# A change to a kernel

A Trainium2 kernel in raw Bass. Each change is traced through the code before it is run; then its result is given, and at the end why.

## The inputs

From the reference program:

~~~python
kernel_name = 'mk_perceiver_d4_seqx_r8_930c6c'
~~~

The reference program's inputs, by name, type and shape:

~~~text
x: float32 [32, 32, 128]
ctx_1024: float32 [32, 257, 128]
mask_SxS2_bk0: bool [32, 257]
L0_xattn_Wq_w: float32 [128, 128]
L0_xattn_Wq_b: float32 [128]
L0_xattn_Wkv_w: float32 [8, 128, 32]
L0_xattn_Wkv_b: float32 [8, 32]
L0_xattn_Wo_w: float32 [128, 128]
L0_xattn_Wo_b: float32 [128]
L0_attn_qkv_w: float32 [128, 384]
L0_attn_qkv_b: float32 [384]
L0_attn_out_w: float32 [128, 128]
L0_attn_out_b: float32 [128]
L0_ffn_rhs: float32 [128, 128]
L1_xattn_Wq: float32 [128, 128]
L1_xattn_Wkv: float32 [128, 256]
L1_attn_Wqk: float32 [128, 128]
L1_attn_bqk: float32 [128]
L1_attn_gamma: float32 [2, 128]
L1_attn_beta: float32 [2, 128]
L1_attn_Wv: float32 [128, 128]
L1_attn_bv: float32 [128]
L1_attn_rel_emb: float32 [32, 1]
L1_ffn_ln1_w: float32 [128]
L1_ffn_ln1_b: float32 [128]
L1_ffn_q_w: float32 [128, 128]
L1_ffn_q_b: float32 [128]
L1_ffn_k_w: float32 [128, 128]
L1_ffn_k_b: float32 [128]
L1_ffn_v_w: float32 [128, 128]
L1_ffn_v_b: float32 [128]
L1_ffn_o_w: float32 [128, 128]
L1_ffn_o_b: float32 [128]
L1_ffn_ln2_w: float32 [128]
L1_ffn_ln2_b: float32 [128]
L1_ffn_router_w: float32 [128, 16]
L1_ffn_fc1_w: float32 [16, 128, 512]
L1_ffn_fc1_b: float32 [16, 512]
L1_ffn_fc2_w: float32 [16, 512, 128]
L1_ffn_fc2_b: float32 [16, 128]
L2_xattn_W_ih: float32 [512, 256]
L2_xattn_W_hh: float32 [512, 128]
L2_xattn_b_ih: float32 [512]
L2_xattn_b_hh: float32 [512]
L2_xattn_Wq: float32 [128, 128]
L2_xattn_Wout: float32 [128, 256]
L2_xattn_b_out: float32 [128]
L2_attn_W_kv_down: float32 [128, 128]
L2_attn_W_k_up: float32 [128, 128]
L2_attn_W_v_up: float32 [128, 128]
L2_attn_W_q: float32 [128, 128]
L2_attn_W_q_rope: float32 [128, 32]
L2_attn_W_k_rope: float32 [128, 32]
L2_attn_W_o: float32 [128, 128]
L2_ffn_wq: float32 [128, 128]
L2_ffn_bq: float32 [128]
L2_ffn_wk: float32 [128, 128]
L2_ffn_bk: float32 [128]
L2_ffn_wv: float32 [128, 128]
L2_ffn_bv: float32 [128]
L2_ffn_wo: float32 [128, 128]
L2_ffn_bo: float32 [128]
L2_ffn_ln1_g: float32 [128]
L2_ffn_ln1_b: float32 [128]
L2_ffn_ln2_g: float32 [128]
L2_ffn_ln2_b: float32 [128]
L2_ffn_wr: float32 [128, 8]
L2_ffn_w1: float32 [8, 128, 512]
L2_ffn_b1: float32 [8, 512]
L2_ffn_w2: float32 [8, 512, 128]
L2_ffn_b2: float32 [8, 128]
L3_xattn_Wq: float32 [128, 128]
L3_xattn_bq: float32 [128]
L3_xattn_Wk: float32 [128, 128]
L3_xattn_bk: float32 [128]
L3_xattn_Wv: float32 [128, 128]
L3_xattn_bv: float32 [128]
L3_attn_Wq: float32 [128, 128]
L3_attn_Wk: float32 [128, 128]
L3_attn_Wv: float32 [128, 128]
L3_attn_Wo: float32 [128, 128]
L3_ffn_gate: float32 [128, 8]
L3_ffn_W1: float32 [8, 128, 256]
L3_ffn_b1: float32 [8, 256]
L3_ffn_W2: float32 [8, 256, 128]
L3_ffn_b2: float32 [8, 128]
~~~

## The kernel

This version passes the check below. Parts that the changes do not touch are left out, as marked.

~~~python
from contextlib import ExitStack
import numpy as np
import concourse.bass as bass
from concourse import mybir
F32 = mybir.dt.float32
BF16 = mybir.dt.bfloat16
ALU = mybir.AluOpType
ACT = mybir.ActivationFunctionType
AX = mybir.AxisListType
P = 128
D = 128
BATCH = 32
SEQ = 32
KEYS = 257
TOKENS = BATCH * SEQ
TILES = TOKENS // P
PER_TILE = P // SEQ
# ... lines 18 to 167 left out
    def w(self, name):
        a, b = self.wcols[name]
        return self.W[:, a:b]
    def c(self, name):
        a, b = self.ccols[name]
        return self.C[:, a:b]
# ... lines 174 to 181 left out
def keep_busy(env, n, bank=7):
    for _ in range(n):
        env.nc.tensor.matmul(env.bank(bank), env.c("ident"), env.C[:, 0:BANK], start=True, stop=True)
def stay_busy(env, n, bank):
    for _ in range(n):
        env.nc.tensor.matmul(env.bank(bank), env.same_place[:, :], env.C[:, 0:BANK // 2].bitcast(BF16), start=True, stop=True)
def over(ap, axis, shape):
    return ap.unsqueeze(axis).broadcast_to(shape)
def norm_transpose(env, src, turned, keep=None, scale=None, shift=None, onward=None):
# ... lines 191 to 260 left out
        self.env, self.ctxT = env, ctxT
# ... lines 262 to 281 left out
        nc, PS = self.env.nc, self.env.PS
# ... lines 283 to 292 left out
        nc, PS = self.env.nc, self.env.PS
# ... lines 294 to 298 left out
class ContextKeys:
    def __init__(self, env, stack, ctxT, weight, done, ready):
        self.env, self.ctxT, self.weight, self.done, self.ready = env, ctxT, weight, done, ready
        self.all = env.sb(stack, "keysT", [P, BATCH, KEYS])
    def on_tensor(self, pe, first, n, banks):
        nc = self.env.nc
        for i in range(n):
            if i >= len(banks):
                pe.wait_ge(self.ready, first + i - len(banks) + 1)
            nc.tensor.matmul(self.env.PS[:, banks[i % len(banks)], 0:KEYS], self.env.w(self.weight),
                             self.ctxT[:, first + i, :], start=True, stop=True).then_inc(self.done, 1)
# ... lines 310 to 315 left out
HALVES = ((0, 1, 2, 3), (4, 5, 6, 7))
LAST_ALONE = ((0, 1, 2, 3), (4, 5, 6), (7,))
class Norm:
    def __init__(self, env, stack, src, turned=None, z=None, scale=None, shift=None, onward=None, plain=None,
                 pieces=HALVES, banks=(0, 1, 2, 3), busy=None, meanwhile=None):
        self.env, self.src, self.turned, self.plain = env, src, turned, plain
        self.scale, self.shift, self.onward = scale, shift, onward
        self.pieces, self.banks, self.busy, self.meanwhile = pieces, banks, busy, meanwhile
# ... lines 324 to 379 left out
        nc, PS = self.env.nc, self.env.PS
# ... lines 381 to 396 left out
        nc, PS = self.env.nc, self.env.PS
# ... lines 398 to 413 left out
def self_attention(env, layer, R, qsrc, kvsrc, scale, onto, causal=False, biases=True, rope=None, qk_rope=False,
# ... lines 415 to 420 left out
    PS = env.PS
    SCORES, TURNED, SUMS = ((0, 1), (2, 3)), (4, 5), (6, 7)
    UNITS = 2 * GROUPS
    with ExitStack() as s:
# ... lines 425 to 436 left out
        if rope or qk_rope:
            rot = env.sb(s, "rot", [P, nb, SEQ])
            rot2 = env.sb(s, "rot2", [P, nb, SEQ])
        if rope:
            krot = [env.sb(s, f"k_rotated{g}", [P, nb, SEQ]) for g in halves]
        if qk_rope:
            qr = [env.sb(s, f"q_rope{g}", [P, BANK]) for g in halves]
            kr = [env.sb(s, f"k_rope{g}", [P, nb, SEQ]) for g in halves]
        names = ("kb_spread", "k_projected", "q_projected", "q_ready", "k_rotated", "keys_ready", "qr_projected",
                 "qr_ready", "kr_projected", "kr_ready", "v_projected", "act_values", "dve_values",
                 "scored", "shifted", "exped", "turned", "probsT_ready",
                 "weighed", "att_ready", "att_turned", "attT_ready", "out_projected", "added")
        S = {n: env.sem(s, n) for n in names}
# ... lines 450 to 456 left out
        if rope:
            K, Q = ((4, 5), (4, 5)), ((2, 3), (4, 5))
        elif qk_rope:
# ... lines 460 to 463 left out
        act_batches, dve_batches = ((0, 1, 2), (3,)) if rope or qk_rope else ((0, 1), (2, 3))
        with nc.Block() as block:
            @block.tensor
            def _(pe):
# ... lines 468 to 481 left out
                def scores(u):
# ... lines 483 to 486 left out
                    if qk_rope:
                        pe.wait_ge(S["qr_ready"], g + 1)
                        pe.wait_ge(S["kr_ready"], g + 1)
                    if u == 1 and not (rope or qk_rope):
# ... lines 491 to 495 left out
                    if causal:
                        for bank, r in pairs:
                            nc.tensor.matmul(PS[:, bank, :], env.same_place[r, :],
                                             over(env.later[r, :], 1, [32, 4 * GROUP, SEQ]), start=True, stop=False)
                    for t in range(GROUP):
                        cols = slice(t * P, (t + 1) * P)
                        if qk_rope:
                            for bank, r in pairs:
                                for b in range(PER_TILE):
                                    n = t * PER_TILE + b
                                    nc.tensor.matmul(PS[32 * b:32 * b + 32, bank, cols], qr[g][r, n * SEQ:(n + 1) * SEQ],
                                                     over(kr[g][r, n, :], 1, [32, 4, SEQ]), start=False, stop=False)
                        for bank, r in pairs:
                            for b in range(PER_TILE):
                                n = t * PER_TILE + b
# ... lines 511 to 514 left out
                def turn(u):
                    pe.wait_ge(S["exped"], u + 1)
                    for c in range(2):
                        if u > 0:
                            pe.wait_ge(S["probsT_ready"], 2 * u - 1 + c)
                        for t in range(GROUP):
                            last = nc.tensor.transpose(PS[:, TURNED[c], t * P:(t + 1) * P], sc[:, u, c, t, :, :], ident)
                        last.then_inc(S["turned"], 1)
                def weigh(u):
                    g, half = u // 2, u % 2
                    if u == 0:
                        pe.wait_ge(S["act_values"], 1)
                        pe.wait_ge(S["dve_values"], 1)
# ... lines 528 to 531 left out
                    for c in range(2):
                        pe.wait_ge(S["probsT_ready"], 2 * u + c + 1)
                        for t in range(GROUP):
                            at = (t * 2 + c) * 4 * E1
                            for b in range(PER_TILE):
                                last = nc.tensor.matmul(PS[32 * b:32 * b + 32, SUMS[half], at:at + 4 * E1],
# ... lines 538 to 555 left out
                if qk_rope:
# ... lines 557 to 559 left out
                if rope:
                    pe.wait_ge(S["k_rotated"], 1)
                    keys(1)
                elif qk_rope:
# ... lines 564 to 567 left out
                    queries(1)
                scores(0)
                if not (rope or qk_rope):
                    stay_busy(env, 4, TURNED[0])
                scores(1)
# ... lines 573 to 578 stand in the diff
                    pe.wait_ge(S["dve_values"], 1)
                    keys(1)
# ... lines 581 to 588 stand in the diff
                weigh(0)
                turn(1)
                weigh(1)
                turn(2)
                weigh(2)
                pe.wait_ge(S["probsT_ready"], 5)
                stay_busy(env, 4, TURNED[0])
# ... lines 596 to 606 left out
            def _(act):
                def keys(g):
                    if rope:
# ... lines 610 to 614 left out
                    for j in range(4):
                        last = nc.scalar.activation(kbd[g][:, :, j, :], krot[g][:, :, :] if rope else banked(K[g][0]),
# ... lines 617 to 619 left out
                def values():
# ... lines 621 to 624 left out
                    last.then_inc(S["act_values"], 1)
# ... lines 626 to 629 left out
                def turned(u):
                    for c in range(2):
                        act.wait_ge(S["turned"], 2 * u + c + 1)
                        nc.scalar.copy(probsT[:, u, c * GROUP:(c + 1) * GROUP, :],
                                       PS[:, TURNED[c], :].rearrange("p (t r) -> p t r", t=GROUP)
# ... lines 635 to 641 left out
                if rope or qk_rope:
# ... lines 643 to 669 left out
            def _(dve):
                def rotate(out, banks, cos, sin):
                    nc.vector.tensor_tensor(rot[:, :, :], banked(banks[0]), over(env.c(cos), 1, [P, nb, SEQ]), ALU.mult)
                    nc.vector.tensor_tensor(rot2[:, :, :], banked(banks[1]), over(env.c(sin), 1, [P, nb, SEQ]),
# ... lines 674 to 682 left out
                def queries(g):
                    dve.wait_ge(S["q_projected"], g + 1)
                    if rope:
# ... lines 686 to 696 left out
                def values():
# ... lines 698 to 701 left out
                    last.then_inc(S["dve_values"], 1)
                def softmax(u):
# ... lines 704 to 709 left out
                    nc.vector.tensor_tensor(sc[:, u, :, :, :, :].rearrange("p c t h k -> p (c t h) k"), raw,
                                            over(tops, 2, [P, 8 * GROUP, SEQ]), ALU.subtract).then_inc(S["shifted"], 1)
                def normalise(u):
                    g, half = u // 2, u % 2
                    dve.wait_ge(S["weighed"], u + 1)
                    sums = PS[:, SUMS[half], 0:32 * E1].rearrange("p (n e) -> p n e", e=E1)
                    nc.vector.reciprocal(inv[:, u, :], sums[:, :, 8])
                    dve.drain()
                    nc.vector.tensor_tensor(
                        att[:, g * GROUP:(g + 1) * GROUP, 64 * half:64 * half + 64].rearrange("p t (n e) -> p t n e", e=8),
                        sums[:, :, 0:8].rearrange("p (t n) e -> p t n e", t=GROUP),
                        over(inv[:, u, :].rearrange("p (t n) -> p t n", t=GROUP), 3, [P, GROUP, 8, 8]), ALU.mult
# ... lines 722 to 727 left out
                if biases:
                    nc.vector.tensor_scalar(kb4[:, :], spread, w("kb"), None, ALU.mult).then_inc(S["kb_spread"], 1)
                    nc.vector.tensor_tensor(R[:, :, :], R[:, :, :], over(w("ob"), 1, [P, TILES, D]), ALU.add)
                if rope:
                    rotate_keys(0)
                queries(0)
                if qk_rope:
# ... lines 735 to 737 left out
                if rope:
                    rotate_keys(1)
                if qk_rope:
                    rotate_shared("qr", by_batch(qr[1]), QR, 1)
                if not (rope or qk_rope):
                    queries(1)
                softmax(0)
                if rope or qk_rope:
                    queries(1)
                if qk_rope:
# ... lines 748 to 759 left out
def cross_attention(env, layer, X, ctxT, qT, dk, scale, biases, onto, early=None, made=None):
# ... lines 761 to 767 left out
    spread, own, fold, ident = env.c(f"spread{dk}"), env.c(f"own_head{dk}"), env.c("fold"), env.c("ident")
    PS = env.PS
    PADDED = 3 * KCH
    bank_of = lambda k, i: 4 * (k % 2) + i
    SUMS, INV, KEY, VALUE = 0, 1, 2, 3
    row = lambda c: slice(rows * c, rows * (c + 1))
    with ExitStack() as s:
        if made is None:
            kT = [env.sb(s, f"kT{y}", [P, KEYS]) for y in range(2)]
# ... lines 777 to 793 left out
        S = {n: env.sem(s, n) for n in names}
        norm = onto(s)
        with nc.Block() as block:
# ... lines 797 to 799 left out
            def _(pool):
                def queries(k):
                    if k >= 2:
                        pool.wait_ge(S["scored"], k - 1)
                    nc.gpsimd.tensor_tensor(qbd[k % 2][:, :, :], over(qT[:, k * SEQ:(k + 1) * SEQ], 1, [P, 4, SEQ]),
                                            over(scaled[:, :], 2, [P, 4, SEQ]), ALU.mult).then_inc(S["q_ready"], 1)
                def inverse(k):
# ... lines 807 to 809 left out
                    nc.gpsimd.tensor_tensor(inv_own[k % 2][:, :, :], over(inv[k % 2][:, :], 2, [P, n_c, rows]),
                                            over(own, 1, [P, n_c, rows]), ALU.mult).then_inc(S["inv_ready"], 1)
                nc.gpsimd.memset(probs[0][:, :, KEYS:PADDED], 0.0)
                nc.gpsimd.memset(probs[1][:, :, KEYS:PADDED], 0.0).then_inc(S["pad_cleared"], 1)
# ... lines 814 to 816 left out
                for k in range(BATCH):
# ... lines 818 to 820 left out
                    for i, tiles in enumerate(norm.pieces[:2]):
                        if k == PER_TILE * (tiles[-1] + 1):
# ... lines 823 to 825 left out
            def _(pe):
                def keys_values(k):
                    if made is None:
                        nc.tensor.matmul(PS[:, bank_of(k, KEY), 0:KEYS], w("k"), ctxT[:, k * KEYS:(k + 1) * KEYS],
                                         start=True, stop=True).then_inc(S["k_projected"], 1)
                    for i in range(3):
                        at = k * KEYS + i * KCH
                        last = nc.tensor.matmul(PS[0:KCH, bank_of(k, VALUE), i * P:(i + 1) * P], ctxT[:, at:at + KCH],
                                                w("v"), start=True, stop=True)
                    last.then_inc(S["v_projected"], 1)
                def scores(k):
# ... lines 837 to 841 left out
                    if k >= 2:
                        pe.wait_ge(S["batch_read"], k - 1)
                        if (k - 2) % PER_TILE == PER_TILE - 1:
                            pe.wait_ge(S["tile_added"], (k - 2) // PER_TILE + 1)
                    for c in range(n_c):
                        last = nc.tensor.matmul(PS[:, bank_of(k, c), 0:KEYS], qbd[k % 2][row(c), :, :], kept[row(c), :],
                                                start=True, stop=True)
                    last.then_inc(S["scored"], 1)
                def turn(k, c):
# ... lines 851 to 853 left out
                    for i in range(3):
                        last = nc.tensor.transpose(PS[0:KCH, bank_of(k, c), i * P:(i + 1) * P],
                                                   probs[k % 2][:, c, i * KCH:(i + 1) * KCH], ident)
                    last.then_inc(S["turned"], 1)
                def weigh(k):
                    pe.wait_ge(S["dve_probsT"], (k + 1) * n_dve)
                    pe.wait_ge(S["act_probsT"], (k + 1) * (n_c - n_dve))
                    for i in range(3):
                        for c in range(n_c):
                            last = nc.tensor.matmul(PS[row(c), bank_of(k, SUMS), 0:P], v[k % 2][:, i, row(c)],
# ... lines 864 to 866 left out
                    for c in range(n_c):
                        last = nc.tensor.matmul(PS[row(c), bank_of(k, INV), 0:SEQ], inv_own[k % 2][:, c, :], fold,
                                                start=True, stop=True)
                    last.then_inc(S["inv_turned"], 1)
                def tile_out(t):
                    k = t * PER_TILE + PER_TILE - 1
                    pe.wait_ge(S["attT_ready"], t + 1)
                    there = PS[:, bank_of(k, INV), P:2 * P]
                    if biases:
                        out = nc.tensor.matmul(there, attT[t % 2][:, :], w("o"), start=True, stop=True)
                    else:
# ... lines 878 to 885 stand in the diff
                        if c == n_c // 2 - 1 and k > 0 and k % PER_TILE == 0:
                            tile_out(k // PER_TILE - 1)
                    if k < LAST:
                        scores(k + 1)
# ... lines 890 to 895 stand in the diff
                norm.on_tensor(pe)
            @block.scalar
            def _(act):
                def keys(k):
                    act.wait_ge(S["k_projected"], k + 1)
                    nc.scalar.activation(kT[k % 2][:, :], PS[:, bank_of(k, KEY), 0:KEYS], ACT.Identity,
                                         bias=w("kb") if biases else 0.0).then_inc(S["kT_ready"], 1)
                def exp(k):
                    for c in range(n_c):
                        act.wait_ge(S["top_ready"], k * (n_c // 2) + c // 2 + 1)
                        nc.scalar.activation(probs[k % 2][:, c, 0:KEYS], PS[:, bank_of(k, c), 0:KEYS], ACT.Exp,
                                             bias=ntop[k % 2][:, c:c + 1], accum_out=total[k % 2][:, c:c + 1]
                                             ).then_inc(S["exped"], 1)
                def last_turned(k):
                    for c in range(n_dve, n_c):
                        act.wait_ge(S["turned"], k * n_c + c + 1)
                        nc.scalar.copy(probsT[k % 2][:, c, :, :],
                                       PS[0:KCH, bank_of(k, c), 0:3 * P].rearrange("p (i r) -> p i r", r=P)
# ... lines 914 to 926 left out
            def _(dve):
                def values(k):
                    dve.wait_ge(S["v_projected"], k + 1)
                    nc.vector.tensor_copy(v[k % 2][:, :, :],
                                          PS[0:KCH, bank_of(k, VALUE), 0:3 * P].rearrange("p (i d) -> p i d", d=D)
                                          ).then_inc(S["v_ready"], 1)
                def maximum(k):
                    dve.wait_ge(S["scored"], k + 1)
                    for c in range(0, n_c, 2):
                        nc.vector.tensor_reduce(ntop[k % 2][:, c:c + 2], PS[:, bank_of(k, c):bank_of(k, c) + 2, 0:KEYS],
                                                AX.X, ALU.max, negate=True).then_inc(S["top_ready"], 1)
                def turned(k, c):
                    dve.wait_ge(S["turned"], k * n_c + c + 1)
                    nc.vector.tensor_copy(probsT[k % 2][:, c, :, :],
                                          PS[0:KCH, bank_of(k, c), 0:3 * P].rearrange("p (i r) -> p i r", r=P)
# ... lines 942 to 947 left out
                def normalise(k):
                    t, j = k // PER_TILE, k % PER_TILE
                    dve.wait_ge(S["weighed"], k + 1)
                    nc.vector.tensor_tensor(oh[:, :, :], PS[:, bank_of(k, SUMS), 0:P].rearrange("p (h q) -> p h q", h=4),
                                            over(spread, 2, [P, 4, SEQ]), ALU.mult)
# ... lines 953 to 956 left out
                    nc.vector.tensor_tensor(attT[t % 2][:, j * SEQ:(j + 1) * SEQ], PS[:, bank_of(k, INV), 0:SEQ], o[:, :],
                                            ALU.mult).then_inc(S["batch_read"], 1)
                    if j == PER_TILE - 1:
# ... lines 960 to 964 left out
                def add(t):
                    k = t * PER_TILE + PER_TILE - 1
                    dve.wait_ge(S["out_projected"], t + 1)
                    nc.vector.tensor_tensor(X[:, t, :], X[:, t, :], PS[:, bank_of(k, INV), P:2 * P], ALU.add
                                            ).then_inc(S["tile_added"], 1)
                nc.vector.tensor_scalar(scaled[:, :], spread, scale, None, ALU.mult).then_inc(S["spread_scaled"], 1)
                if biases:
                    nc.vector.tensor_tensor(X[:, :, :], X[:, :, :], over(w("ob"), 1, [P, TILES, D]), ALU.add)
# ... lines 973 to 977 left out
                for k in range(BATCH):
                    for c in range(n_dve):
                        turned(k, c)
                        if c == n_c // 2 - 1 and k > 0 and k % PER_TILE == 0:
                            add(k // PER_TILE - 1)
# ... lines 983 to 988 left out
                    for i, tiles in enumerate(norm.pieces[:2]):
                        if k == PER_TILE * (tiles[-1] + 1):
                            norm.stats(dve, i)
                        if k == PER_TILE * (tiles[-1] + 1) + 1:
# ... lines 993 to 997 left out
def single_cross_attention(env, layer, X, ctxT, ctx_rows, rows_loaded, qT, mask, scale, onto):
# ... lines 999 to 1002 left out
    PS = env.PS
    SCORES, TURNED, SUMS, BACK, OUT = (0, 1), (2, 3), (4, 5), 6, 7
    Q, QB = (2, 3), 4
    PADDED = 3 * KCH
    with ExitStack() as s:
# ... lines 1008 to 1019 left out
        S = {n: env.sem(s, n) for n in names}
        norm = onto(s)
        with nc.Block() as block:
            @block.tensor
            def _(pe):
                def scores(t):
# ... lines 1026 to 1029 left out
                    for j in range(PER_TILE):
                        r = slice(32 * j, 32 * j + 32)
                        last = nc.tensor.matmul(PS[r, SCORES[t % 2], 0:KEYS], kq[:, t * P + 32 * j:t * P + 32 * j + 32],
                                                ctxT[:, t * PER_TILE + j, :], start=True, stop=True)
                    last.then_inc(S["scored"], 1)
                def turn(t):
# ... lines 1036 to 1040 left out
                    for i in range(3):
                        last = nc.tensor.transpose(PS[0:KCH, TURNED[t % 2], i * P:(i + 1) * P],
# ... lines 1043 to 1093 left out
            def _(act):
# ... lines 1095 to 1100 left out
                def sums(t):
# ... lines 1102 to 1104 left out
                    nc.scalar.copy(cx[t % 2][:, :], PS[:, SUMS[t % 2], 0:D]).then_inc(S["cx_ready"], 1)
# ... lines 1106 to 1167 left out
def int8_matmul(env, X, z, keys, onto):
    nc = env.nc
    env.stage()
    PS = env.PS
    WT = env.w("L0f_T")
    ident = env.c("ident")
    with ExitStack() as s:
# ... lines 1175 to 1185 left out
        S = {n: env.sem(s, n) for n in names}
        norm = onto(s)
        with nc.Block() as block:
            @block.vector
            def _(dve):
# ... lines 1191 to 1207 left out
                rounded(qz[:, :, :], z[:, :, :], over(zi[:, :], 2, [P, TILES, D])).then_inc(S["z_rounded"], 1)
# ... lines 1209 to 1256 left out
def laplacian_attention(env, X, zT, bias_in, bias_placed, onto):
    nc = env.nc
    env.stage()
    PS = env.PS
    mu, std = float(np.sqrt(0.5)), float(np.sqrt(0.25 * np.pi))
    w = lambda n: env.w("L1a_" + n)
    SCORES, OUT = 4, (6, 7)
    blocks = [P, TILES, SEQ]
    with ExitStack() as s:
# ... lines 1266 to 1275 left out
        weights = env.sb(s, "weights_by_tile", [P, TILES, PER_TILE, SEQ])
        names = ("qk_projected", "qk_swished", "qk_ready", "v_projected", "v_biased", "v_ready", "scored", "sim_ready",
                 "gelu_ready", "weights_ready", "weighed")
        S = {n: env.sem(s, n) for n in names}
        norm = onto(s)
        with nc.Block() as block:
            @block.tensor
            def _(pe):
                for h in range(2):
                    nc.tensor.matmul(env.bank(h), w("qk"), zT[:, h * BANK:(h + 1) * BANK], start=True, stop=True
                                     ).then_inc(S["qk_projected"], 1)
                for t in range(TILES):
                    last = nc.tensor.matmul(PS[:, 2 + t // 4, (t % 4) * P:(t % 4 + 1) * P],
                                            zT[:, t * P:(t + 1) * P], w("v"), start=True, stop=True)
                last.then_inc(S["v_projected"], 1)
                for t in range(TILES):
                    if t % 4 == 0:
                        pe.wait_ge(S["qk_ready"], t // 4 + 1)
                    for j in range(PER_TILE):
# ... lines 1295 to 1298 left out
                stay_busy(env, 24, 5)
# ... lines 1300 to 1323 left out
            def _(dve):
                dve.wait_ge(bias_placed, PER_TILE * LOADED)
# ... lines 1326 to 1334 left out
                nc.vector.tensor_tensor(v[:, :, :], PS[:, 2:4, :].rearrange("p h (t d) -> p (h t) d", t=4),
                                        over(w("vb"), 1, [P, TILES, D]), ALU.add).then_inc(S["v_biased"], 1)
                dve.wait_ge(S["scored"], 1)
                nc.vector.scalar_tensor_tensor(sim[:, :, :], PS[:, SCORES, 0:TILES * SEQ].rearrange("p (t q) -> p t q", q=SEQ),
                                               1.0 / (SEQ * std), over(bias[:, :], 1, blocks), ALU.mult, ALU.add)
# ... lines 1340 to 1350 left out
                nc.vector.tensor_tensor(weights[:, :, :, :], sim[:, :, :].unsqueeze(2).broadcast_to([P, TILES, PER_TILE, SEQ]),
                                        over(past, 1, [P, TILES, PER_TILE, SEQ]), ALU.mult
# ... lines 1353 to 1360 left out
def route(env, gates, gatesT, zT, router, n_experts, capacity, floor, factor, places=None, products=None, kept=None):
    nc = env.nc
    env.stage()
    PS = env.PS
# ... lines 1365 to 1367 left out
    with ExitStack() as s:
# ... lines 1369 to 1375 left out
        S = {n: env.sem(s, n) for n in names}
        with nc.Block() as block:
            @block.tensor
            def _(pe):
                for t in range(TILES):
                    last = nc.tensor.matmul(PS[:, 0, t * E:(t + 1) * E], zT[:, t * P:(t + 1) * P], router,
                                            start=True, stop=True)
                last.then_inc(S["logits_done"], 1)
# ... lines 1384 to 1390 stand in the diff
                    nc.tensor.matmul(PS[:, 1, 0:2 * TILES * E], env.c("upto"), flat, start=True, stop=True)
                    nc.tensor.matmul(PS[:, 2, 0:2 * TILES * E], env.c("ones"), flat, start=True, stop=True
                                     ).then_inc(S["summed"], 1)
                    if products is not None:
                        pe.wait_ge(products.rows_ready, 11)
                        products.rows_on_tensor(pe, 11, ROWS_IN[5:])
                    else:
                        stay_busy(env, 18, 5)
# ... lines 1399 to 1412 left out
            def _(dve):
                def st_over(i):
                    return st[:, :, i:i + 1].broadcast_to(full)
                def best(out, values):
# ... lines 1417 to 1420 left out
                    nc.vector.tensor_tensor(out, out, over(env.c("first_wins")[:, 0:E], 1, full), ALU.mult)
# ... lines 1422 to 1441 left out
                if capacity is not None:
# ... lines 1443 to 1459 left out
                    nc.vector.scalar_tensor_tensor(hot, run[:, src, :, :], float(capacity), hot,
# ... lines 1461 to 1481 left out
def experts(env, X, Y, zT, gates, gatesT, dram, b2, n_experts, hidden, func, onto=None, store=None):
    nc = env.nc
    env.stage()
    PS = env.PS
# ... lines 1486 to 1488 left out
    with ExitStack() as s:
# ... lines 1490 to 1493 left out
        S = {n: env.sem(s, n) for n in names}
        loaded = [env.sem(s, f"expert_loaded{i}") for i in range(2)]
        norm = onto(s) if onto is not None else None
        head_start(env, [S[n] for n in ("fc2_done", "hidden_ready", "added")])
        with nc.Block() as block:
# ... lines 1499 to 1514 left out
            def _(pe):
# ... lines 1516 to 1521 left out
                with pe.Fori(0, n_experts // 2) as i:
                    for x in range(2):
                        e = i * 2 + x
                        pe.wait_ge(loaded[x], i * 16 + 16)
                        for u in range(units):
# ... lines 1527 to 1533 left out
                            nc.tensor.matmul(PS[:, u % 4, :], wt[x][:, f * P:(f + 1) * P],
                                             zT[:, half * BANK:(half + 1) * BANK], start=True, stop=True
# ... lines 1536 to 1575 left out
            def _(dve):
# ... lines 1577 to 1593 left out
                for x in range(2):
                    e = n_experts - 2 + x
                    dve.wait_ge(S["gate_copied"], e + 1)
                    for t in range(TILES):
                        weighted(e, x, t)
                        if x == 1 and norm is not None:
                            for i, tiles in enumerate(norm.pieces[:-1]):
# ... lines 1601 to 1603 left out
                if norm is not None:
                    norm.last_pieces(dve, len(norm.pieces) - 1)
def scattered_experts(env, X, Y, onto, z, scale, shift, gates, gatesT, places, kept, capacity, scratch, dram, b2,
# ... lines 1607 to 1609 left out
    PS = env.PS
    n_f = hidden // P
    cols = hidden + n_f * D + n_f
    C = capacity
# ... lines 1614 to 1616 left out
    XIN, SLOTS_OUT, HIDDEN, B2, SPARE = 0, (1, 4), (2, 3), (5, 6), 7
# ... lines 1618 to 1621 left out
    with ExitStack() as s:
# ... lines 1623 to 1637 left out
        S = {n: env.sem(s, n) for n in names}
# ... lines 1639 to 1641 left out
        with nc.Block() as block:
# ... lines 1643 to 1659 left out
            def _(pe):
# ... lines 1661 to 1671 left out
                stay_busy(env, 6, SPARE)
                dispatch(0)
                for e in range(n_experts):
# ... lines 1675 to 1684 left out
                    else:
                        stay_busy(env, 4, SPARE)
# ... lines 1687 to 1691 left out
                            at = hidden + f * D
                            last = nc.tensor.matmul(PS[:, SLOTS_OUT[x], i * D:(i + 1) * D], h[:, f, i:C:slot_tiles],
                                                    wt[w][:, at:at + D], start=f == 0, stop=f == n_f - 1)
                    last.then_inc(S["fc2_done"], 1)
# ... lines 1696 to 1702 stand in the diff
                norm.on_tensor(pe)
            @block.scalar
            def _(act):
                for e in range(n_experts):
# ... lines 1707 to 1721 left out
            def _(dve):
                def know_slots(e):
                    nc.vector.tensor_tensor(slot_of[e % 2][:, :, :], places[:, :, e:e + 1].broadcast_to(slots),
                                            over(env.c("slot_number")[:, 0:C], 1, slots), ALU.is_equal
# ... lines 1726 to 1759 left out
                for i, tiles in enumerate(norm.pieces):
# ... lines 1761 to 1768 left out
                    if i + 1 < len(norm.pieces):
                        norm.stats(dve, i)
                norm.last_pieces(dve, len(norm.pieces) - 1)
# ... lines 1772 to 1786 left out
def context_lstm(env, X, zT, ctxT, products, onto):
    nc = env.nc
    env.stage()
    PS = env.PS
# ... lines 1791 to 1794 left out
    GATES, CTX, OUT = (0, 7), 5, 6
    TURNED, SCORES = (1, 2), (3, 4)
    HALF = 4
    with ExitStack() as s:
# ... lines 1799 to 1818 left out
        probs = [env.sb(s, f"probs{x}", [P, KEYS]) for x in range(2)]
# ... lines 1820 to 1824 left out
        names = ("weights_ready", "gx_done", "gx_ready", "last_rows_done", "cleared",
# ... lines 1826 to 1828 left out
        S = {n: env.sem(s, n) for n in names}
        norm = onto(s, outs[:, :, :].rearrange("p b t -> p (b t)").rearrange("p (t d) -> p t d", d=D))
        head_start(env, [S["attn_ready"]])
        with nc.Block() as block:
            @block.vector
            def _(dve):
# ... lines 1835 to 1851 left out
                nc.vector.memset(PS[:, CTX, :], 0.0)
                dve.drain()
                dve.sem_inc(S["cleared"], 1)
                dve.wait_ge(S["last_rows_done"], 1)
# ... lines 1856 to 1866 stand in the diff
                        if n >= 3:
                            pe.wait_ge(S["gx_ready"], n - 2)
# ... lines 1869 to 1874 stand in the diff
                for i in range(4):
                    for half in range(2):
                        n = 2 * i + half
                        b = slice(half * BATCH // 2, (half + 1) * BATCH // 2)
                        act.wait_ge(S["gx_done"], n + 1)
# ... lines 1880 to 1883 left out
        with nc.Block() as block:
            @block.tensor
            def _(pe):
# ... lines 1887 to 1898 left out
                def score(x, i):
                    for j in range(4):
                        last = nc.tensor.matmul(PS[32 * j:32 * j + 8, SCORES[x], 0:KEYS], hbd[:, j, HALF * x + i, :],
                                                keysT[:, 8 * j + HALF * x + i, :], start=i == 0, stop=i == HALF - 1)
                    return last
                def turn_probs(x):
                    for c in range(2):
                        last = nc.tensor.transpose(PS[:, TURNED[x], c * P:(c + 1) * P],
                                                   probs[x][:, c * P:(c + 1) * P], ident)
                    return last
                def weigh(x, c, i):
                    for j in range(4):
                        last = nc.tensor.matmul(PS[32 * j:32 * j + 8, CTX, 0:D], pT[x][:, c, j, i, :],
# ... lines 1912 to 1917 left out
                for t, (now, then) in enumerate((GATES, GATES[::-1]) * (SEQ // 2)):
# ... lines 1919 to 1923 left out
                    nc.tensor.matmul(PS[:, TURNED[0], :], ident, zT[:, 0:BANK],
# ... lines 1925 to 1960 left out
            def _(act):
                for t, now in enumerate(GATES * (SEQ // 2)):
# ... lines 1963 to 1967 left out
                    for x in range(2):
                        act.wait_ge(S["top_ready"], t * 2 + x + 1)
                        nc.scalar.activation(probs[x][:, :], PS[:, SCORES[x], 0:KEYS], ACT.Exp, bias=ntop[x][:, :],
# ... lines 1971 to 1977 left out
            def _(dve):
                def by_row(values):
                    return values.rearrange("p (j i) -> p j i", i=8)
                def spread_probs(x, c):
                    cols = PS[:, TURNED[x], c * P:(c + 1) * P].rearrange("p (j i) -> p j i", i=32)
                    mine = own_row[:, HALF * x:HALF * (x + 1), :]
                    return nc.vector.tensor_tensor(pT[x][:, c, :, :, :], cols[:, :, HALF * x:HALF * (x + 1)]
                                                   .unsqueeze(3).broadcast_to([P, 4, HALF, 8]),
                                                   over(mine, 1, [P, 4, HALF, 8]), ALU.mult)
                def top(x):
                    return nc.vector.tensor_reduce(ntop[x][:, :], PS[:, SCORES[x], 0:KEYS], AX.X, ALU.max, negate=True)
# ... lines 1989 to 1994 left out
                for t in range(SEQ):
# ... lines 1996 to 2001 left out
                    nc.vector.scalar_tensor_tensor(gate_spread[:, :, :, :], by_row(gt[:, 2, :]).unsqueeze(3)
                                                   .broadcast_to([P, 4, 8, 8]), 1.0,
                                                   over(own_row, 1, [P, 4, 8, 8]), ALU.add, ALU.mult)
# ... lines 2005 to 2022 left out
                    nc.vector.tensor_tensor(last_prob[0][:, :], probs[0][:, KEYS - 1:KEYS], in_half[0][:, :],
# ... lines 2024 to 2028 left out
                    nc.vector.scalar_tensor_tensor(last_prob[1][:, :], probs[1][:, KEYS - 1:KEYS], in_half[1][:, :],
# ... lines 2030 to 2032 left out
                    nc.vector.scalar_tensor_tensor(cx[:, :], lastrow[:, :], last_prob[1][:, :], PS[:, CTX, 0:D],
# ... lines 2034 to 2059 left out
def perceiver(nc, dram, wcols, ccols, x_in, out):
    with ExitStack() as top:
        env = Env(nc, top)
        env.wcols, env.ccols = wcols, ccols
        env.W = env.sb(top, "weights", [P, dram["weights"].shape[1]])
        env.C = env.sb(top, "constants", [P, dram["constants"].shape[1]])
        env.PS = top.enter_context(nc.psum_tensor("banks", [P, 8, BANK], F32))
        X = env.sb(top, "X", [P, TILES, D])
        zT = env.sb(top, "zT", [P, TOKENS])
        ctx_flat = env.sb(top, "ctxT", [P, BATCH * KEYS + 1])
        ctxT = ctx_flat[:, 0:BATCH * KEYS].rearrange("p (b k) -> p b k", k=KEYS)
        mask_in = env.sb(top, "mask_words", [P, KEYS, 2], mybir.dt.int32)
        mask = env.sb(top, "mask", [P, KEYS])
        env.same_place = env.sb(top, "same_place", [P, P], BF16)
        env.later = env.sb(top, "later_masked", [P, SEQ], BF16)
        env.v_own = env.sb(top, "v_own", [P, PER_TILE, TILES, 4, 4, E1])
# ... lines 2076 to 2085 left out
        env.own_rows = env.sb(top, "own_rows", [P, 16], mybir.dt.uint32)
        env.spare_rows = env.sb(top, "spare_rows", [P, 16], mybir.dt.uint32)
# ... lines 2088 to 2091 left out
        x_loaded, ctx_loaded, rest_loaded, rows_loaded, buckets_loaded, bias_summed, bias_copied, \
            bias_stored, bias_placed, stored, rows_done, rows_ready = (
            top.enter_context(nc.semaphore(n))
            for n in ("x_loaded", "ctx_loaded", "rest_loaded", "rows_loaded", "buckets_loaded", "bias_summed",
                      "bias_copied", "bias_stored", "bias_placed", "stored", "rows_done", "rows_ready"))
        with nc.Block() as block:
            @block.sync
            def _(sp):
                first = wcols["L0x_ob"][1]
                sp.dma_start(X[:, :, :], x_in.rearrange("(t b) s d -> (b s) t d", b=PER_TILE)).then_inc(x_loaded, 16)
                sp.dma_start(env.C[:, :], dram["constants"]).then_inc(x_loaded, 16)
                sp.dma_start(env.W[:, 0:first], dram["weights"][:, 0:first]).then_inc(x_loaded, 16)
                sp.dma_start(ctxT, dram["ctxT"]).then_inc(ctx_loaded, 16)
                sp.dma_start(env.W[:, first:], dram["weights"][:, first:]).then_inc(rest_loaded, 16)
                for j in range(PER_TILE):
# ... lines 2107 to 2112 left out
                                 ).then_inc(scratch_cleared, 16)
                    sp.dma_start(by_token[n][0:2 * TOKENS, :].rearrange("(p c) d -> p (c d)", p=P), zeros[:, :]
                                 ).then_inc(scratch_cleared, 16)
                sp.wait_ge(x_loaded, 3 * LOADED)
            @block.vector
            def _(dve):
                dve.wait_ge(x_loaded, 3 * LOADED)
                nc.vector.tensor_copy(env.own_rows[:, :], env.c("own_rows")).then_inc(rows_made, 1)
                nc.vector.tensor_copy(env.spare_rows[:, :], env.c("spare_rows")).then_inc(rows_made, 1)
            @block.gpsimd
            def _(pool):
                nc.gpsimd.memset(zeros[:, :], 0.0).then_inc(rows_made, 1)
                nc.gpsimd.memset(env.v_own[:, :, :, :, :, :], 0.0)
                nc.gpsimd.memset(ctx_flat[:, BATCH * KEYS:], 0.0)
        class Early:
            def on_sync(self, block):
                @block.sync
                def _(sp):
                    sp.wait_ge(bias_copied, 2)
                    sp.dma_start(bias_dram[:, :], bias_row[:, :]).then_inc(bias_stored, 16)
            def on_tensor(self, pe):
                pe.wait_ge(rest_loaded, 5 * LOADED)
                pe.wait_ge(buckets_loaded, LOADED)
                for h in range(2):
                    nc.tensor.matmul(env.PS[0:1, 6 + h, :], env.w("L1a_rel")[0:SEQ], buckets[:, h * BANK:(h + 1) * BANK],
                                     start=True, stop=True).then_inc(bias_summed, 1)
            def on_scalar(self, act):
                for h in range(2):
                    act.wait_ge(bias_summed, h + 1)
                    nc.scalar.copy(bias_row[:, h * BANK:(h + 1) * BANK], env.PS[0:1, 6 + h, :]).then_inc(bias_copied, 1)
            def on_vector(self, dve):
                nc.vector.tensor_copy(env.v_own[:, :, :, :, :, 8].rearrange("p b t c h -> p (b t c) h"),
                                      over(env.c("block_of"), 1, [P, 16 * TILES, 4]))
                nc.vector.tensor_copy(env.same_place[:, :].rearrange("p (b q) -> p b q", q=SEQ),
                                      over(env.c("fold"), 1, [P, PER_TILE, SEQ]))
                nc.vector.tensor_copy(env.later[:, :], env.c("causal"))
            def mask_words(self, dve):
                dve.wait_ge(rest_loaded, 5 * LOADED)
                nc.vector.tensor_scalar(mask[:, :], mask_in[:, :, 0], -1.0, -MASKED, ALU.add, ALU.mult)
        def place_bias(sp):
            sp.wait_ge(bias_stored, LOADED)
            sp.wait_ge(scratch_cleared, 4 * LOADED)
            for j in range(PER_TILE):
                sp.dma_start(bias_in[32 * j:32 * j + 32, :], bias_dram.rearrange("o (k q) -> (o k) q", q=SEQ)
                             ).then_inc(bias_placed, 16)
        def level0():
            with ExitStack() as s:
                qT = env.sb(s, "qT", [P, TOKENS])
                norm_transpose(env, X, zT, onward=(qT, env.w("L0x_q"), env.w("L0x_qb")))
                with nc.Block() as block:
                    @block.sync
# ... lines 2164 to 2170 stand in the diff
                keys = ContextKeys(env, s, ctxT, "L1x_k", l1_keys_done, l1_keys_ready)
                def last_keys(pe):
                    pe.wait_ge(keys.ready, 21)
                    keys.on_tensor(pe, 21, 11, (5, 4, 6, 7))
# ... lines 2175 to 2177 left out
                self_attention(env, "L0a_", X, zT, zT, 8 ** -0.5, lambda t, spare, banks, busy: Norm(env, t, X, z=z),
                               causal=True, loads=place_bias, tail=keys)
                int8_matmul(env, X, z, keys, lambda t: Norm(env, t, X, zT, onward=(qT, env.w("L1x_q"), None),
                                                            banks=(6, 7, 0, 1), meanwhile=(last_keys, last_copies)))
                cross_attention(env, "L1x_", X, ctx_flat, qT, 8, 8 ** -0.5, False,
                                lambda t: Norm(env, t, X, zT, pieces=LAST_ALONE, busy=4), made=keys)
            early.close()
        def mixture_norm(layer, t, Y, z=None, banks=(0, 1, 2, 3), busy=5, meanwhile=None):
            return Norm(env, t, X, zT, z, env.w(layer + "ln1w"), env.w(layer + "ln1b"), plain=Y, banks=banks, busy=busy,
                        meanwhile=meanwhile)
        def level1(Y, z, products):
            laplacian_attention(env, X, zT, bias_in, bias_placed, lambda t: mixture_norm("L1f_", t, Y, meanwhile=(
                lambda pe: products.rows_on_tensor(pe, 0, (5, 2, 3)),
                lambda act: products.rows_on_scalar(act, 0, (5, 2, 3)))))
            mixture("L1f_", Y, 16, 512, 2 * TOKENS // 16, ACT.Gelu, 8 ** -0.5, True, lambda t: Norm(env, t, X, zT, z),
                    z=z, products=products)
        def mixture(layer, Y, n, hidden, capacity, func, scale, causal, onto, loads=None, z=None, products=None):
# ... lines 2195 to 2200 left out
            self_attention(env, layer, Y, zT, zT, scale,
                           lambda t, spare, banks, busy: Norm(env, t, Y, zT, z, scale2, shift2,
                                                              banks=banks, busy=busy, meanwhile=rows_first),
# ... lines 2204 to 2206 left out
            with ExitStack() as s:
# ... lines 2208 to 2211 left out
                route(env, gates, gatesT, zT, env.w(layer + "r"), n, capacity, eps, DROP, places, products, kept)
                scattered_experts(env, X, Y, onto, z, scale2, shift2, gates, gatesT, places, kept, capacity,
                                 (lists[layer], by_token[layer], listed[layer], scattered[layer]),
                                 dram[layer + "experts"], *rest, products=products)
        def levels12():
            with ExitStack() as late:
                Y = env.sb(late, "Y", [P, TILES, D])
                with ExitStack() as s:
                    z_latent = env.sb(s, "z_latent", [P, TOKENS])
                    with ExitStack() as made:
                        products = ContextRows(env, made, ctxT, rows_done, rows_ready)
                        level1(Y, z_latent[:, :].rearrange("p (t d) -> p t d", d=D), products)
                        context_lstm(env, X, zT, ctxT, products, lambda t, spare: Norm(
                            env, t, X, zT, spare, busy=4, onward=(z_latent, env.w("L2a_down"), None)))
                    self_attention(env, "L2a_", X, zT, z_latent, 40 ** -0.5,
                                   lambda t, spare, banks, busy: mixture_norm("L2f_", t, Y, spare, banks, busy),
                                   causal=True, biases=False, qk_rope=True)
# ... lines 2229 to 2235 left out
                mixture("L2f_", Y, 8, 512, TOKENS // 4, ACT.Relu, 8 ** -0.5, False,
                        lambda t: Norm(env, t, X, zT, onward=(qT, env.w("L3x_q"), env.w("L3x_qb")), busy=2), load_rows,
                        z=qT[:, :].rearrange("p (t d) -> p t d", d=D))
                single_cross_attention(env, "L3x_", X, ctxT, ctx_rows, rows_loaded, qT, mask, 128 ** -0.5,
                                       lambda t: Norm(env, t, X, zT, pieces=LAST_ALONE, busy=4))
        def level3():
            with ExitStack() as s:
                gates = env.sb(s, "gates", [P, TILES, 8])
                gatesT = env.sb(s, "gatesT", [8, TOKENS])
                self_attention(env, "L3a_", X, zT, zT, 8 ** -0.5,
                               lambda t, spare, banks, busy: Norm(env, t, X, zT, spare, banks=banks, busy=busy),
                               causal=True, biases=False, rope="pair")
                route(env, gates, gatesT, zT, env.w("L3f_r"), 8, None, 1e-12, 1.0)
                experts(env, X, None, zT, gates, gatesT, dram["L3f_experts"], env.w("L3f_b2"), 8, 256, ACT.Relu,
                        store=(out.rearrange("(t b) s d -> (b s) t d", b=PER_TILE), stored))
        for level in (level0, levels12, level3):
            level()
def kernel(**inputs):
# ... lines 2254 to 2266 left out
    ctxT, ctx_rows = ctx.transpose(2, 0, 1), chunked_rows(ctx)
    arrays = {
        "x": inputs["x"], "weights": weights, "constants": tables, "buckets": bucket_rows(),
        "mask": np.asarray(inputs["mask_SxS2_bk0"]).astype(np.int64),
        "ctxT": ctxT, "ctx_rows": ctx_rows,
# ... lines 2272 to 2282 left out
~~~

## The check

Each version is built for the chip and then run in the instruction-level simulator with its race detector on. The run must end, and the outputs must be finite and agree with the reference within bounds. A version can fail by a data race, a semaphore race, a deadlock, NaN or inf, wrong values, a read of memory that it has not written, or a refusal by the build. The simulator fills memory that was never written with NaN and refuses most reads of bytes that still belong to an earlier tile.

## Change 1, to the kernel above

~~~diff
--- before.py
+++ after.py
@@ -573,6 +573,7 @@
                 if rope:
                     pe.wait_ge(S["k_rotated"], 2)
                     queries(1)
+                    stay_busy(env, 13, TURNED[0])
                     pe.wait_ge(S["q_ready"], 2)
                 if qk_rope:
                     pe.wait_ge(S["act_values"], 1)
@@ -581,8 +582,9 @@
                     queries(1)
                     pe.wait_ge(S["qr_ready"], 2)
                     project(KR[1], ("kr", "krs"), kvsrc, 1, "kr_projected")
+                    stay_busy(env, 12, TURNED[0])
                     pe.wait_ge(S["kr_ready"], 2)
-                stay_busy(env, 6 if rope or qk_rope else 2, TURNED[0])
+                stay_busy(env, 2, TURNED[0])
                 scores(2)
                 turn(0)
                 scores(3)
@@ -878,8 +880,10 @@
                         out = nc.tensor.transpose(there, attT[t % 2][:, :], ident)
                     out.then_inc(S["out_projected"], 1)
                 keys_values(0)
+                stay_busy(env, 5, 4)
                 scores(0)
                 keys_values(1)
+                stay_busy(env, 6, 4)
                 for k in range(BATCH):
                     for c in range(n_c):
                         turn(k, c)
@@ -890,6 +894,7 @@
                     weigh(k)
                     if k + 2 < BATCH:
                         keys_values(k + 2)
+                stay_busy(env, 6, bank_of(0, VALUE))
                 tile_out(TILES - 1)
                 if early is not None:
                     early.on_tensor(pe)
@@ -1384,7 +1389,7 @@
                 if products is not None:
                     products.rows_on_tensor(pe, 6, ROWS_IN[0:5])
                 else:
-                    stay_busy(env, 14, 5)
+                    stay_busy(env, 14 if capacity is not None else 27, 5)
                 if capacity is not None:
                     pe.wait_ge(S["hot_ready"], 1)
                     flat = m[:, :, :, :].rearrange("p n t e -> p (n t e)")
@@ -1696,7 +1701,7 @@
                 if products is not None:
                     products.keys_on_tensor(pe, KEYS_IN)
                 else:
-                    stay_busy(env, 18, SPARE)
+                    stay_busy(env, 29, SPARE)
                     for i in range(3):
                         pe.wait_ge(fetched[i], LOADED)
                         stay_busy(env, 5, SPARE)
@@ -1856,11 +1861,6 @@
                 nc.vector.tensor_copy(lastrow[:, :], PS[:, CTX, 0:D])
             @block.tensor
             def _(pe):
-                pe.wait_ge(S["cleared"], 1)
-                for j in range(4):
-                    last = nc.tensor.matmul(PS[32 * j:32 * j + 8, CTX, 0:D], ctxT[:, 8 * j:8 * j + 8, KEYS - 1],
-                                            w("oc"), start=True, stop=True)
-                last.then_inc(S["last_rows_done"], 1)
                 for i in range(4):
                     for half in range(2):
                         n = 2 * i + half
@@ -1869,6 +1869,11 @@
                         nc.tensor.matmul(PS[:, n % 3, :], w("ihx")[:, i * P:(i + 1) * P],
                                          zT[:, half * BANK:(half + 1) * BANK], start=True, stop=True
                                          ).then_inc(S["gx_done"], 1)
+                pe.wait_ge(S["cleared"], 1)
+                for j in range(4):
+                    last = nc.tensor.matmul(PS[32 * j:32 * j + 8, CTX, 0:D], ctxT[:, 8 * j:8 * j + 8, KEYS - 1],
+                                            w("oc"), start=True, stop=True)
+                last.then_inc(S["last_rows_done"], 1)
             @block.scalar
             def _(act):
                 act.wait_ge(S["weights_ready"], 1)
@@ -2164,7 +2169,7 @@
                     def _(sp):
                         sp.wait_ge(ctx_loaded, LOADED)
                 cross_attention(env, "L0x_", X, ctx_flat, qT, 16, 16 ** -0.5, True,
-                                lambda t: Norm(env, t, X, zT, pieces=LAST_ALONE), Early())
+                                lambda t: Norm(env, t, X, zT, pieces=LAST_ALONE, busy=4), Early())
             with ExitStack() as s:
                 qT = env.sb(s, "qT", [P, TOKENS])
                 z = env.sb(s, "z", [P, TILES, D])
~~~

### Trace

1. The hunks in the diff's order.
- self_attention, rope branch: 13 `stay_busy` matmuls into `TURNED[0]` (bank 4), between `queries(1)` and the wait `q_ready >= 2`.
- self_attention, qk_rope branch: 12 into bank 4, between `project(KR[1], ...)` and `kr_ready >= 2`. The shared call falls from 6 to 2.
- cross_attention start: 5 and then 6 matmuls into bank 4, around `scores(0)` and `keys_values(1)`.
- cross_attention end: 6 into `bank_of(0, VALUE)` = bank 3, before the last `tile_out`.
- route: 14 becomes 27 in bank 5 when `capacity` is None.
- scattered_experts: 18 becomes 29 in bank 7.
- context_lstm: the `last_rows_done` matmuls (bank 5) and their wait on `cleared` move behind the eight gx matmuls (banks 0 to 2).
- L0x Norm: gains `busy=4`.

2. What one `stay_busy` touches. It issues `nc.tensor.matmul(env.bank(bank), env.same_place[:, :], env.C[:, 0:BANK // 2].bitcast(BF16), start=True, stop=True)`. With BANK = 512, 256 fp32 words become 512 bf16 columns. The output is 512 fp32, which is the whole 2 KiB bank on 128 partitions. It overwrites data and carries no wait. It reads `same_place` and the constants. Both operands are bf16, in SBUF, so the instruction is legal.

3. Rope branch, used by L3a with `rope="pair"`. Where do the queries of half 1 land? The line `K, Q = ((4, 5), (4, 5)), ((2, 3), (4, 5))` gives K[0] = K[1] = (4, 5), Q[0] = (2, 3), Q[1] = (4, 5). The wait `pe.wait_ge(S["k_rotated"], 2)` frees banks 4 and 5 from the rotated keys, and `queries(1)` then fills them. The vector queue's `queries(g)` waits `q_projected >= g + 1`, and `rotate` reads `banked(banks[0])` and `banked(banks[1])`, so bank 4 is read after `q_projected` reaches 2.

4. Half 1 in order. On the tensor queue: `queries(1)` writes banks 4 and 5 and raises `q_projected` to 2. Next, with no wait between, come 13 full overwrites of bank 4. Only after them stands `pe.wait_ge(S["q_ready"], 2)`. Before the change the padding stood behind that wait, so the vector read was over. Now the vector read of bank 4 depends only on `q_projected`, which fires ahead of the padding. Nothing orders the 13 writes against that read. The Trainium skill's PSUM page says that a TensorE write and a VectorE read on one bank and quadrant at once raise a collision, and matmuls write in issue order, so the projection is destroyed as well. This is a race whatever the timing.

5. The qk_rope branch (L2a). The banks of `KR[1]` are set in lines 460 to 463, which are left out. Whether bank 4 holds `kr` or `qr` data at that point cannot be read here. The placement is of the same kind, before `kr_ready >= 2`, and stays open.

6. cross_attention start, PSUM side. `bank_of(1, 0)` is 4. `keys_values(0)` uses banks 2 and 3, `scores(0)` starts at bank 0, and `keys_values(1)` uses 6 and 7. Bank 4 gets its first real data from `scores(1)`, issued later on the same in-order queue at k = 0. No reader of bank 4 exists before that. The PSUM side is clean.

7. cross_attention start, SBUF side. Who writes `env.same_place` before the first call? L0x is the first cross attention, run with `Early()`. The only printed write is `nc.vector.tensor_copy(env.same_place[:, :]...)` in `Early.on_vector`, whose name and the `early` argument tie it to this same cross_attention's vector program. The call line is left out. Before the change the printed L0x tensor program held no `stay_busy`, and its Norm had no `busy`. The separate helper `keep_busy` reads only the constants, `env.c("ident")` and `env.C`.

8. L0x in order. On the tensor queue: four matmuls of `keys_values(0)`, then five reads of `same_place`. No printed wait stands between block entry and those reads. On the vector queue: `scaled`, the `X` plus `ob` add over 1024 elements, and `on_vector` at an unseen place. The tensor queue reaches its first read after work of similar length, so the read may come before or after the copy. No printed semaphore links them. Either outcome is an unordered read against a write; if the read comes first, the bytes were never written. So a race stands here too, earlier in the program than step 4, with a possible unwritten read beside it.

9. cross_attention end. After k = 31 the padding takes bank 3. Its last user is k = 30: with four chunks, the turned probabilities of c = 3, whose reader ACT is awaited by `act_probsT` in `weigh(30)`. With two chunks it holds the values of k = 30, whose wait is in unseen lines of `scores`. `tile_out(7)` uses `bank_of(31, INV)` = 5, so there is no overlap.

10. Route and experts. The calls only lengthen existing ones on the same banks 5 and 7, at the same queue positions. The products held in bank 5 belong to the other arm of the `if`. Nothing new overlaps.

11. context_lstm. Could the move make a cycle? The gx matmuls wait `gx_ready >= n - 2` for n = 3 to 7, raised by ACT after `gx_done` and `weights_ready`. The vector queue clears bank 5, increments `cleared`, and waits `last_rows_done`. The tensor queue reaches that increment once ACT has drained gx. If `weights_ready` is raised after the vector wait, a cycle would arise; its line is unseen, so no finding. The memset to bank 5 does not meet banks 0 to 2.

12. L0x `busy=4`: Norm's tensor body is unseen. Its matmuls read `same_place` late, in `norm.on_tensor`, where `on_vector` may already be ordered by other waits.

13. Weighing. Two unordered pairs are found. The rope one is certain from printed lines: bank 4 is overwritten before `q_ready`. The L0x one is met first: the tensor queue reads `same_place` while the vector queue writes it, with no printed wait. An unwritten read is possible on that same access, but depends on timing and on the unseen call position, while the missing order holds on any schedule. The forecast is a data race.

Verdict before the run: it fails with a data race (chance of passing: 3 in 100).

### Result

The version read memory that it had not written, or went out of bounds.

~~~text
RuntimeError: Attempt to read data for sbuf tensor same_place_8 (id: 13) accessed memory that's uninitialized
~~~

## Trying a fix

Steps 7 and 8: `same_place_8` is the operand of the new `stay_busy(env, 5, 4)`. The copy must precede every reader, the Norm's included, so it belongs in the opening block. Step 4's overwrite, and likely step 5's, is mended by putting its padding behind the wait.

~~~diff
--- before.py
+++ after.py
@@ -574,6 +574,6 @@
                     pe.wait_ge(S["k_rotated"], 2)
                     queries(1)
+                    pe.wait_ge(S["q_ready"], 2)
                     stay_busy(env, 13, TURNED[0])
-                    pe.wait_ge(S["q_ready"], 2)
                 if qk_rope:
                     pe.wait_ge(S["act_values"], 1)
@@ -583,6 +583,6 @@
                     pe.wait_ge(S["qr_ready"], 2)
                     project(KR[1], ("kr", "krs"), kvsrc, 1, "kr_projected")
+                    pe.wait_ge(S["kr_ready"], 2)
                     stay_busy(env, 12, TURNED[0])
-                    pe.wait_ge(S["kr_ready"], 2)
                 stay_busy(env, 2, TURNED[0])
                 scores(2)
@@ -2125,4 +2125,6 @@
                 nc.vector.tensor_copy(env.own_rows[:, :], env.c("own_rows")).then_inc(rows_made, 1)
                 nc.vector.tensor_copy(env.spare_rows[:, :], env.c("spare_rows")).then_inc(rows_made, 1)
+                nc.vector.tensor_copy(env.same_place[:, :].rearrange("p (b q) -> p b q", q=SEQ),
+                                      over(env.c("fold"), 1, [P, PER_TILE, SEQ]))
             @block.gpsimd
             def _(pool):
@@ -2149,6 +2151,4 @@
                 nc.vector.tensor_copy(env.v_own[:, :, :, :, :, 8].rearrange("p b t c h -> p (b t c) h"),
                                       over(env.c("block_of"), 1, [P, 16 * TILES, 4]))
-                nc.vector.tensor_copy(env.same_place[:, :].rearrange("p (b q) -> p b q", q=SEQ),
-                                      over(env.c("fold"), 1, [P, PER_TILE, SEQ]))
                 nc.vector.tensor_copy(env.later[:, :], env.c("causal"))
             def mask_words(self, dve):
~~~

The copy now follows `dve.wait_ge(x_loaded, 3 * LOADED)`, which covers the constants, and the block's end stands before every reader. Both attention paddings follow the reads of their banks. No count or allocation changes. The remaining risks are unseen lines: the bank that the L0x Norm's `busy=4` overwrites beside `Early`'s banks 6 and 7, and the origin of `weights_ready` in `context_lstm`. A pass is likelier than not. Chance of passing: 80 in 100.

The patched version passed the check.

The run confirms that `same_place`, written before the L0x block, cures the unwritten read; it was not run on a chip. The rope and qk_rope moves were not tested alone, and bank 4's use in the qk_rope branch is a guess at left-out lines. Both give up padding during the waits. The opening block is one place for the copy, not the only one: a semaphore on the copy, awaited by the tensor queue before its first `stay_busy`, would order the pair as well.

## Why change 1 failed

The stated check decides: this read of SBUF bytes never written stops the run, whatever is done with the result. Before the change, the end of L0x's block likely stood between the copy and its first reader.

On a chip the missing order would be a hazard, since the overview page says that engines meet only through semaphores. Wrong output from this read alone is unlikely, as `scores(1)` overwrites bank 4 with `start=True` (not run).

The trace in hindsight. Step 8 found the right access, but the forecast built on it named the wrong kind of failure. It supposes "work of similar length". The printed code gives no times to support that: the tensor queue needs four matmuls before its first `stay_busy`, while `on_vector` makes the `env.v_own` copy over 512 elements per partition before the `same_place` copy, which step 8 left out. The place of the `on_vector` call is not printed; the vector program has `scaled` and the `X` plus `ob` add as well if the call follows them. With the write late, the read finds unwritten bytes and the simulator stops there. Step 13 ranked the missing order above the unwritten read.

Step 4's second fault follows from the printed lines if, as the bank table indicates, `queries(1)` fills `Q[1]`: nothing orders the overwrite of bank 4 after the vector read. Steps 4 and 13 are too certain in two points: the lines of `queries` are left out, and whether the projection is lost before it is read depends on timing. The failing run stopped before it, so no run showed it. The patched version lacks it, since the 13 matmuls stand behind that wait. In step 9, the four-chunk case leaves bank 3's reader as ACT only if `n_dve` is at most 3, which is not printed.

To carry over. When padding that reads a shared constant tile is added to an earlier phase, find the tile's first write and check that the end of an earlier block or a wait orders it before the new read. If the write is made on another engine with no such order, the fault is there on any schedule; this check reports it as an unwritten read where the read comes first in the simulated run.
